# A change to a kernel

A Trainium2 kernel in raw Bass. Each change is traced through the code before it is run; then its result is given, and at the end why.

## The inputs

From the reference program:

~~~python
kernel_name = 'mk_lm_tower_d2_tok_ids1024_r4_b1ab86'
~~~

The reference program's inputs, by name, type and shape:

~~~text
x: int32 [2, 1024]
L0_tok_emb_weight: float32 [50257, 256]
L0_tok_lora_A: float32 [16, 50257]
L0_tok_lora_B: float32 [256, 16]
L0_attn_wq: float32 [256, 256]
L0_attn_bq: float32 [256]
L0_attn_wk: float32 [256, 256]
L0_attn_bk: float32 [256]
L0_attn_wv: float32 [256, 256]
L0_attn_bv: float32 [256]
L0_attn_wo: float32 [256, 256]
L0_attn_bo: float32 [256]
L0_attn_wi1: float32 [128, 256]
L0_attn_bi1: float32 [128]
L0_attn_wi2: float32 [1, 128]
L0_attn_bi2: float32 [1]
L0_ffn_gate_w: float32 [8, 256]
L0_ffn_expert_bias: float32 [8]
L0_ffn_w_up: float32 [8, 352, 256]
L0_ffn_w_down: float32 [8, 256, 352]
L0_ffn_shared_w_up: float32 [352, 256]
L0_ffn_shared_w_down: float32 [256, 352]
L1_attn_wq_lat: float32 [256, 64]
L1_attn_wk_lat: float32 [256, 64]
L1_attn_wv_lat: float32 [256, 64]
L1_attn_wq_heads: float32 [64, 256]
L1_attn_wk_heads: float32 [64, 256]
L1_attn_wv_heads: float32 [64, 256]
L1_attn_w_proj: float32 [256, 256]
L1_attn_b_proj: float32 [256]
L1_ffn_expert_sel: float32 [32, 256]
L1_ffn_keys: float32 [32, 256, 128]
L1_ffn_values: float32 [32, 128, 256]
~~~

## The kernel

This version passes the check below. Parts that the changes do not touch are left out, as marked.

~~~python
from contextlib import ExitStack
import concourse.bass as bass
from concourse import mybir
from concourse.bass import ds
F32 = mybir.dt.float32
F32R = mybir.dt.float32r
BF16 = mybir.dt.bfloat16
I32 = mybir.dt.int32
U32 = mybir.dt.uint32
ALU = mybir.AluOpType
ACT = mybir.ActivationFunctionType
AX = mybir.AxisListType
P = 128
B, S, D = 2, 1024, 256
N = B * S
NT = N // P
KD = D // P
QW = 512
NQ = N // QW
TQ = QW // P
R = 16
H, HD = 16, 16
G4 = 4
NU = B * H // G4
# ... lines 25 to 27 left out
QROWS = 96
E0, HID = 8, 352
HCH = [(c, min(P, HID - c)) for c in range(0, HID, P)]
# ... lines 31 to 36 left out
NXG, NY, NW, NYG = 4, 3, 3, 3
TOP0 = 2
SLOTS0 = (S * TOP0 // P + E0) * P
NQ0 = SLOTS0 // (2 * P)
# ... lines 41 to 43 left out
NPS = 4
# ... lines 45 to 48 left out
class Plan:
    def __init__(self, layer):
        self.layer = layer
        self.chunk = CK if layer == 0 else P
        self.nch = len(KCH) if layer == 0 else S // P
        if layer == 0:
            self.exps = [(qh, c, n, 0, QW) for qh in range(2) for c, (_, n) in enumerate(KCH)]
            self.maxes = [(qt, 0, TOPK, h, 1) for qt in range(S // P) for h in range(G4)]
            self.ahead = 7
        else:
            self.exps = []
            for qh, order in enumerate(((0, 3, 2, 1), (0, 7, 6, 5, 4, 3, 2, 1))):
                for c in order:
                    first = max(0, c * P - qh * QW)
                    self.exps.append((qh, c, P, first, QW - first))
            self.maxes = []
            for qt in range(S // P):
                for k0 in range(0, (qt + 1) * P, QW):
                    w = min(QW, (qt + 1) * P - k0)
                    per = min(G4, QW // w)
                    self.maxes += [(qt, k0, w, h, per) for h in range(0, G4, per)]
            self.ahead = 8
        self.ne, self.nm = len(self.exps), len(self.maxes)
        self.first = [min(g for g, e in enumerate(self.exps) if e[0] == qh) for qh in range(2)]
        self.last = [max(g for g, e in enumerate(self.exps) if e[0] == qh) for qh in range(2)]
        self.cuts = [g for g, e in enumerate(self.exps) if layer == 1 and e[1] * P >= e[0] * QW]
    def sequence(self):
        span = 3 * self.ne
        maxima = sorted([((v - 1) * span - self.ahead + i * span / self.nm, ("max", v, i))
                         for v in range(1, NU) for i in range(self.nm)] +
                        [(v * span - self.ahead + 1.5, ("maxrow", v)) for v in range(1, NU)])
        seq = [("max", 0, i) for i in range(self.nm)]
        early = [m for at, m in maxima if at < 0]
        seq += early[:2] + [("maxrow", 0)] + early[2:]
        for u in range(NU):
            for g in range(self.ne):
                rest = [("values", u, g - 1)] if g else [("values", u - 1, self.ne - 1)] if u else []
                if g == 1 and u:
                    rest.append(("turn", u - 1, 1))
                if g == self.last[0] + 2:
                    rest.append(("turn", u, 0))
                for k, part in enumerate(([("scores", u, g, 0)], [("scores", u, g, 1)], rest)):
                    slot = span * u + 3 * g + k
                    seq += part + [m for at, m in maxima if slot <= at < slot + 1]
        return seq + [("values", NU - 1, self.ne - 1), ("turn", NU - 1, 1)]
RINGED = ("max", "maxrow", "turn", "xot", "xpr", "xtr", "xgate", "xrank", "xeid",
          "sup", "sdn", "pt", "pu", "pd", "ytr", "lat", "pc", "vv", "fmax")
RING, WIDE = (4, 5, 7), (4, 5, 7, 0, 1, 2, 3, 6)
# ... lines 97 to 105 left out
def shared_steps(c):
    return [("sup", c, m) for m in range(len(HCH))] + [("sdn", c, half) for half in range(2)]
def pair_steps(qq):
    out = [("pt", *divmod(qq + 2, NQ0))] if qq + 2 < B * NQ0 else []
    if 0 <= qq + 1 < B * NQ0:
        out += [("pu", *divmod(qq + 1, NQ0), part) for part in range(2)]
    return out + ([("pd", *divmod(qq, NQ0))] if qq >= 0 else [])
def latent_steps(c):
    return [("ytr", c, k) for k in range(KD)] + [("lat", c, 0), ("lat", c, 1)] + \
        [("pc", 4 * c + i) for i in range(4)] + [("vv", c, 0), ("vv", c, 1)]
def norm_steps(b):
    return [("ystat", b, c, half) for c in range(2) for half in range(2)] + [("ysd", b)] + \
        [("ynorm", b, c, half) for c in range(2) for half in range(2)]
def middle():
    p1 = project_steps(1)
    at = [p1.index(x) for x in (("xpr", 1, 0, 0), ("xstat", 1, 0, 0), ("xstat", 1, 1, 0), ("xnorm", 1, 0, 0))]
    norms, columns = [x for x in p1[at[3]:] if x[0] == "xnorm"], [x for x in p1[at[3]:] if x[0] != "xnorm"]
    r0, r1 = route_steps(0), route_steps(1)
    shared, lat = [shared_steps(c) for c in range(NQ)], [latent_steps(c) for c in range(NQ)]
    up = len(HCH)
    out = [("left",)] + p1[:at[0]] + r0[:4] + p1[at[0]:at[0] + 1] + r0[4:6] + [("xrow", 0)] + p1[at[0] + 1:at[2]] + r0[6:]
    out += p1[at[2]:at[3]] + norms + shared[0][:up] + [("pw", q) for q in range(2)] + shared[1][:up] + shared[0][up:]
    out += columns + r1[:4] + shared[1][up:]
    for qq in range(-2, B * NQ0):
        out += pair_steps(qq)
        if qq == -2:
            out += r1[4:5]
        elif qq == -1:
# ... lines 134 to 152 stand in the diff
        out.append(s)
        out += seq[at + i * gap:at + (i + 1) * gap]
    return out + seq[at + len(steps) * gap:]
class Steps:
    def __init__(self, plan, parts):
        self.plan, self.all, self.where, self.count = plan, [], {}, {}
        k = 0
        for ring, seq in parts:
            cursor = 0
            for s in seq:
                at = None
                if s[0] in RINGED:
                    bank = ring[cursor % len(ring)]
                    cursor += 1
                    at = (k, bank, self.count.get(bank, 0))
                    self.count[bank] = at[2] + 1
                    k += 1
                self.all.append((*s, at))
                self.where[s] = at
    def bank_uses(self, step):
        _, bank, use = self.where[step]
        return bank, use + 1
    def last_maxes(self, v, kind, nm):
        last = {}
        for i in range(nm):
            bank, n = self.bank_uses(("max", v, i) if kind == "max" else (kind, i))
            last[bank] = n
        return last.items()
def lm_tower(nc, ids, table, loraB, wq, wk, wv, wo, wi1, wi2, bq, bk, bv, bo, bi1, bi2,
# ... lines 182 to 184 left out
    with ExitStack() as ctx:
        def sb(name, shape, dt=F32):
            return ctx.enter_context(nc.sbuf_tensor(name, shape, dt))
        def sem(name):
            return ctx.enter_context(nc.semaphore(name))
# ... lines 190 to 193 left out
        oN = sb("oN", [P, 8, NU, G4, HD])
        with ExitStack() as early:
            vaug = early.enter_context(nc.sbuf_tensor("vaug", [P, NU, 8, G4, 32], F32))
            arena = early.enter_context(nc.sbuf_tensor("arena", [P, 16384], F32))
        wbig = sb("wbig", [P, E1, 2 * D])
        tail = sb("tail", [P, 8192])
        ks = sb("ks", [P, 3, G4, S], BF16)
        qs = arena[:, 0:6144].bitcast(BF16).rearrange("p (a h t) -> p a h t", a=3, h=G4)
        pT = arena[:, 6144:10240].rearrange("p (a h t) -> p a h t", a=2, h=G4)
        oc = arena[:, 10240:11264].rearrange("p (a t) -> p a t", a=2)
        vst = arena[:, 11264:14336].rearrange("p (a c j r) -> p a c j r", a=3, c=8, j=G4)
        rows = arena[:, 0:NT * (D + R)].rearrange("p (t d) -> p t d", t=NT)
        aT = arena[0:R, 8192:8192 + N]
        oN_flat = oN[:].rearrange("p t u j r -> p (t u j r)")
        hi = oN_flat[:, 0:1024].rearrange("p (a t) -> p a t", a=2)
        sel = oN_flat[:, 1024:1024 + 8 * TOPK].rearrange("p (t k) -> p t k", t=8)
        xcT = oN_flat[:, 3480:3480 + KD * TOPK].rearrange("p (k n) -> p k n", k=KD)
        junk = qs[:, 2, :, :]
        junk_eq = arena[:, 13312:13824].bitcast(BF16).rearrange("p (b n) -> p b n", n=P)
        qf = arena[:, 6144:8192].rearrange("p (a t) -> p a t", a=NPS)
        rem = arena[:, 8192:10240].rearrange("p (a t) -> p a t", a=NPS)
        parts = arena[:, 10240:13312].bitcast(BF16).rearrange("p (a s t) -> p a s t", a=NPS, s=3)
        row = arena[:, 13824:15872].rearrange("p (b n) -> p b n", b=B)
# ... lines 217 to 225 stand in the diff
        hr0 = arena[:, 11456:12224].bitcast(BF16).rearrange("p (a m t) -> p a m t", a=2, m=3)
        hq0 = arena[:, 12224:12992].bitcast(BF16).rearrange("p (a m t) -> p a m t", a=2, m=3)
        xn_flat = xn[:].rearrange("p t d -> p (t d)")
        wpair = [w.bitcast(BF16).rearrange("p (i n) -> p i n", i=2) for w in
                 (arena[:, 13312:13312 + WCAT], arena[:, 13312 + WCAT:13312 + 2 * WCAT], xn_flat[:, 0:WCAT])]
        xg0 = oN_flat[:, 0:1024].bitcast(BF16).rearrange("p (a i d) -> p a i d", a=NXG, i=2)
        yg0 = oN_flat[:, 1792:3840].bitcast(BF16).rearrange("p (a k d) -> p a k d", a=8, k=TOP0)
        y0 = oN_flat[:, 1024:1792].bitcast(BF16).rearrange("p (a i d) -> p a i d", a=NY, i=2)
        xgT = tail[:, 0:1024].rearrange("p (a i k t) -> p a i k t", a=2, i=2, k=KD)
        hT = tail[:, 1024:1536].rearrange("p (a i t) -> p a i t", a=2, i=2)
        yb = tail[:, 1536:1536 + NY * 512].rearrange("p (a i d) -> p a i d", a=NY, i=2)
        wbuf = tail[:, 3072:3072 + NW * 1024].rearrange("p (a i n) -> p a i n", a=NW, i=2)
        ksf = ks[:].rearrange("p a h t -> p (a h t)").bitcast(F32)
        xg = ksf[:, 0:512 * NXG].rearrange("p (a i d) -> p a i d", a=NXG, i=2)
        xT_flat = xT[:].rearrange("p k n -> p (k n)")
        xTr = xT_flat[:, 0:2048].rearrange("p (k n) -> p k n", k=KD)
        slotted = xT_flat[:, 2048:3072].rearrange("p (t k e) -> p t k e", k=TOP1, e=E1)
        ger = xT_flat[:, 2048:2304].rearrange("p (t e) -> p t e", e=E1)
# ... lines 244 to 248 left out
        oTb = arena[:, 14336:16384].rearrange("p (a k t) -> p a k t", a=2, k=KD)
# ... lines 250 to 274 left out
        before = sb("before", [P, P])
# ... lines 276 to 282 left out
        impc = sb("impc", [P, B, 8])
# ... lines 284 to 326 left out
        qd = nc.dram_tensor("q_parts", [3, B, D, S], BF16, kind="Internal").ap()
        kd = nc.dram_tensor("k_parts", [3, B, D, S], BF16, kind="Internal").ap()
        xs_d = [nc.dram_tensor(f"sorted_x{g}", [n, D], F32, kind="Internal").ap() for g, n in enumerate(SLOTS)]
        w0_d = nc.dram_tensor("expert0_weights", [P, E0 * WCAT], BF16, kind="Internal").ap()
        xs0_d = [nc.dram_tensor(f"sorted0_x{b}", [SLOTS0, D], BF16, kind="Internal").ap() for b in range(B)]
        ys0_d = [nc.dram_tensor(f"sorted0_y{b}", [SLOTS0, D], BF16, kind="Internal").ap() for b in range(B)]
        ys_d = [nc.dram_tensor(f"sorted_y{g}", [n, D], F32, kind="Internal").ap() for g, n in enumerate(SLOTS)]
        ids_in, table_in = sem("ids_in"), [sem(f"rows_in{c}") for c in range(NQ)]
        w_emb, w_l0, w_l0b, w_proj_in, w_l1 = sem("w_emb"), sem("w_l0"), sem("w_l0b"), sem("w_proj_in"), sem("w_l1")
        w_moe, w_moeb, w0_cast = sem("w_moe"), sem("w_moeb"), sem("expert0_weights_cast")
        consts, ones_in = sem("consts"), sem("ones_ready")
# ... lines 338 to 347 left out
        pc_mm, pc_f, pc_12, pc_3 = sem("piece_mm"), sem("piece_f"), sem("piece_12"), sem("piece_3")
        pc_r = sem("piece_rest")
        pc_out = [sem(f"piece_out{a}") for a in range(NPS)]
# ... lines 351 to 359 left out
        mx_mm = [sem(f"ring_step{l}") for l in range(2)]
# ... lines 361 to 368 left out
        clear0, xrow_in, sc0_out = sem("sorted0_rows_cleared"), [sem(f"scaled_rows{k}") for k in range(TOP0)], [sem(f"rows0_scattered{b}") for b in range(B)]
        xg0_in = [sem(f"pair0_rows_in{a}") for a in range(NXG)]
        hs_f, hs_in, hr_in, hq_in = sem("shared_relu"), sem("shared_square"), sem("pair0_relu"), sem("pair0_square")
        y0_in, w0_in, y0_out = sem("pair0_result"), sem("pair0_weights"), [sem(f"pair0_stored{a}") for a in range(NY)]
# ... lines 373 to 381 left out
        PLANS = [Plan(0), Plan(1)]
        seq1 = PLANS[1].sequence()
        seq1 = [s for s in seq1 if s[:2] != ("max", 0)]
        seq1 = weave(seq1, seq1.index(("scores", NU - 1, 0, 0)), 1, project_steps(0) + route_steps(0))
        seq0 = PLANS[0].sequence()
        seq0 = weave(seq0, seq0.index(("scores", NU - 1, 0, 0)), 1, project_steps(0))
        STEPS = [Steps(PLANS[0], [(RING, seq0), (WIDE, middle())]),
                 Steps(PLANS[1], [(RING, seq1), (WIDE, [("left",)] + project_steps(1)), ((0, 1), route_steps(1))])]
        NPC0 = 12
# ... lines 391 to 399 left out
        def _(sp):
# ... lines 401 to 412 left out
            for i, w in enumerate((wq_lat, wk_lat, wv_lat, wv_lat)):
                sp.dma_start(wl_sb[:, :, i, :], kparts(w)).then_inc(w_l1, 16)
            for i, (w, r) in enumerate(((wq_heads, 0), (wk_heads, LAT), (wv_heads, 0))):
# ... lines 416 to 419 left out
            def store_pieces(first, n, where, base):
                for s in range(first, first + n):
                    sp.wait_ge(pc_3, s + 1)
                    sp.wait_ge(pc_12, s + 1)
                    dst, b, cg, c0, w = where(s - base)
                    sp.dma_start(dst[:, b, cg * P:(cg + 1) * P, c0:c0 + w].rearrange("s p t -> p s t"),
                                 parts[:, s % NPS, :, 0:w]).then_inc(pc_out[s % NPS], 16)
            def load(layer, u, a):
                nk = TOPK if layer == 0 else S
                for src, dst, sel_, w in ((qd, qs, QPART, S), (kd, ks, KPART, nk)):
                    for r, part in enumerate(sel_):
# ... lines 431 to 434 left out
            def load_group(u, r):
                for src, dst, sel_ in ((qd, qs, QPART), (kd, ks, KPART)):
                    rows_ = src[sel_[r]].rearrange("b (g j r) t -> (b g) r j t", g=G4, j=G4)
                    sp.dma_start(dst[16 * r:16 * r + 16, u, :, :], rows_[u]).then_inc(qk_in[1][u], 16)
            def pieces_stored(n):
                for a in range(NPS):
                    sp.wait_ge(pc_out[a], 16 * ((n - a + NPS - 1) // NPS))
# ... lines 442 to 452 left out
            def attention_dma(layer):
                steps = STEPS[layer]
                def mrow(u):
                    bank, n = steps.bank_uses(("maxrow", u))
                    sp.wait_ge(mx_free[layer][bank], n)
                    sp.dma_start(qs[QROWS:QROWS + 1, u % 3, :, :].rearrange("o h (q j) -> o (h q) j", j=P),
# ... lines 459 to 461 left out
                for v in range(2, NU):
# ... lines 463 to 467 left out
                mrow(NU - 1)
            def q0(i):
                b, i = divmod(i, 6)
                return (qd, b, i // 2, (i % 2) * QW, QW) if i < 4 else (kd, b, i - 4, 0, TOPK)
            store_pieces(0, NPC0 // B, q0, 0)
            first_loads(NPC0 // B)
            store_pieces(NPC0 // B, NPC0 // B, q0, 0)
            pieces_stored(NPC0)
# ... lines 476 to 478 left out
            for b in range(B):
# ... lines 480 to 483 left out
            sp.dma_start(shu_sb[:, :, :], kparts(sh_up)).then_inc(w_moe, 16)
            for m, (c, n) in enumerate(HCH):
                sp.dma_start(shd_sb[0:n, m, :], sh_down[c:c + n, :]).then_inc(w_moe, 16)
# ... lines 487 to 491 left out
            def load_pair0(b, q):
                qq = NQ0 * b + q
                if q == 0:
                    sp.wait_ge(sc0_out[b], 16 * NROW)
                if qq >= NXG:
                    b_, q_ = divmod(qq - NXG, NQ0)
                    sp.wait_ge(mx_mm[0], STEPS[0].where[("pt", b_, q_)][0] + 1)
                sp.dma_start(xg0[:, qq % NXG, :, :],
                             xs0_d[b][2 * P * q:2 * P * (q + 1), :].rearrange("(i p) d -> p i d", p=P))\
                  .then_inc(xg0_in[qq % NXG], 16)
            def store_pair0(b, q):
                qq = NQ0 * b + q
                sp.wait_ge(y0_in, qq + 1)
                sp.dma_start(ys0_d[b][2 * P * q:2 * P * (q + 1), :].rearrange("(i p) d -> p i d", p=P),
                             y0[:, qq % NY, :, :]).then_inc(y0_out[qq % NY], 16)
            bank, n = STEPS[0].bank_uses(("xot", 1, 1, KD - 1))
            sp.wait_ge(mx_free[0][bank], n)
            for qq in range(NXG):
                load_pair0(0, qq)
            for qq in range(B * NQ0):
                if qq + NXG < B * NQ0:
                    load_pair0(*divmod(qq + NXG, NQ0))
                store_pair0(*divmod(qq, NQ0))
            def q1(i):
# ... lines 516 to 529 stand in the diff
            sp.wait_ge(act_left, 5)
            for i in range(8):
                e = slice(i * E1 // 8, (i + 1) * E1 // 8)
                sp.dma_start(wbig[:, e, :], e_w[:, e, :]).then_inc(wbig_in, 16)
            def load_pair(q):
                g, j = PAIRS[q]
                if j == 0:
                    sp.wait_ge(sc_out[g], 16 * TOP1 * GROUPS[g][1])
                if q >= NXG:
                    sp.wait_ge(x_turned, q - NXG + 1)
                sp.dma_start(xg[:, q % NXG, :, :],
                             xs_d[g][2 * P * j:2 * P * (j + 1), :].rearrange("(i p) d -> p i d", p=P))\
                  .then_inc(xg_in[q % NXG], 16)
            def store_pair(q):
                g, j = PAIRS[q]
                sp.wait_ge(y_in, q + 1)
                sp.dma_start(ys_d[g][2 * P * j:2 * P * (j + 1), :].rearrange("(i p) d -> p i d", p=P),
                             yb[:, q % NY, :, :]).then_inc(y_out[q % NY], 16)
            for q in range(NXG):
# ... lines 549 to 564 left out
        def _(pool):
# ... lines 566 to 591 left out
            def add_bias(first, bias):
                for c in range(NQ):
# ... lines 594 to 597 left out
            def third_part(s, w):
                a = s % NPS
                pool.wait_ge(pc_12, s + 1)
                if s >= NPS:
                    pool.wait_ge(pc_out[a], 16 * (s // NPS))
                nc.gpsimd.tensor_tensor(parts[:, a, 2, 0:w], rem[:, a, 0:w], parts[:, a, 1, 0:w],
                                        ALU.subtract).then_inc(pc_3, 1)
            def second_part(s, w):
                a = s % NPS
                pool.wait_ge(pc_f, s + 1)
                if s >= NPS:
                    pool.wait_ge(pc_out[a], 16 * (s // NPS))
                link(nc.gpsimd.tensor_tensor(rem[:, a, 0:w], qf[:, a, 0:w], parts[:, a, 0, 0:w], ALU.subtract))
                nc.gpsimd.tensor_copy(parts[:, a, 1, 0:w], rem[:, a, 0:w]).then_inc(pc_12, 1)
            def attention_pool(layer):
                plan = PLANS[layer]
                ne, nch, keys, cuts = plan.ne, plan.nch, plan.chunk, plan.cuts
                def stage_values(u):
                    if u >= 2:
                        pool.wait_ge(p_free[layer], ne * (u - 2) + 2)
                    nc.gpsimd.tensor_copy(vst[0:keys, u % 3, 0:nch, :, :], vaug[0:keys, u, 0:nch, :, :])\
# ... lines 619 to 642 left out
                for what, *i, _ in STEPS[layer].all:
                    if what == "values":
# ... lines 645 to 647 left out
                        if g == 0 and u < NU - 1:
# ... lines 649 to 658 left out
            nc.gpsimd.memset(vaug[:], 1.0).then_inc(ones_in, 1)
            pool.wait_ge(ones_in, 1)
            nc.gpsimd.memset(ks[QROWS:QROWS + 1, :, :, :], -1.0).then_inc(ones_in, 1)
            pool.wait_ge(ones_in, 2)
            for s in range(NPC0):
                w = QW if s % 6 < 4 else TOPK
                second_part(s, w)
                third_part(s, w)
            nc.gpsimd.dma_start(w0_d, w_cat).then_inc(w0_cast, 16)
            for a in range(NPS):
                pool.wait_ge(pc_out[a], 16 * NPC0 // NPS)
# ... lines 670 to 678 left out
            def gather0(t):
                b = t // 8
                if t % 8 == 0:
                    for a in range(NY):
                        pool.wait_ge(y0_out[a], 16 * len(range(a, NQ0 * (b + 1), NY)))
                if t >= 8:
                    pool.wait_ge(comb0, t - 7)
                for k in range(TOP0):
                    nc.gpsimd.indirect_dma_start(
                        yg0[:, t % 8, k, :], None, ys0_d[b],
                        bass.IndirectOffsetOnAxis(posu[:, t, k:k + 1].bitcast(U32), 0))\
                      .then_inc(yg_in[t % 8], 16)
            def batch_bias(b):
                pool.wait_ge(x_norm[1], 4 * b + 4)
                for c in (2 * b, 2 * b + 1):
                    hc = h[:, c * TQ:(c + 1) * TQ, :]
                    nc.gpsimd.tensor_tensor(hc, hc, bp_sb[:].unsqueeze(1).broadcast_to([P, TQ, D]), ALU.add)\
                      .then_inc(biased, 1)
            pool.wait_ge(clear0, 16 * B)
            scatter0(0)
            scatter0(1)
            bank, n = STEPS[0].bank_uses(("xot", 1, 1, KD - 1))
            pool.wait_ge(mx_free[0][bank], n)
# ... lines 702 to 718 stand in the diff
            def gather(g):
                t0, n = GROUPS[g]
                for a in range(NY):
                    pool.wait_ge(y_out[a], 16 * len(range(a, GFIRST[g + 1], NY)))
                for t in range(t0, t0 + n):
                    if t >= NYG:
                        pool.wait_ge(combined, t - NYG + 1)
                    for k in range(TOP1):
                        nc.gpsimd.indirect_dma_start(
                            yg[:, t % NYG, k, :], None, ys_d[g],
                            bass.IndirectOffsetOnAxis(posu[:, t, k:k + 1].bitcast(U32), 0))\
                          .then_inc(yg_in[t % NYG], 16)
            for b in range(B):
                for t in range(8):
                    for k in range(TOP1):
                        scatter(b, t, k)
            bank, n = STEPS[1].bank_uses(("xot", 1, 1, KD - 1))
            pool.wait_ge(mx_free[1][bank], n)
# ... lines 737 to 739 left out
        def _(dve):
# ... lines 741 to 755 left out
            def normalize(i, c):
                dve.wait_ge(sd_in, 4 * i + c + 1)
                link(nc.vector.reciprocal(rstd[:], sd[:]))
                for t in range(TQ):
                    ins = nc.vector.tensor_scalar(xn[:, c * TQ + t, :], h[:, c * TQ + t, :], mv[:, t, 0:1],
                                                  rstd[:, t:t + 1], ALU.subtract, ALU.mult)
# ... lines 762 to 764 left out
            def attention_dve(layer):
                steps = STEPS[layer]
                free = mx_free[layer]
                def max_step(v, i, k, bank, of=layer):
                    nm = PLANS[of].nm
# ... lines 770 to 777 left out
                    if i < nm - 1:
                        return
                    for b, n in steps.last_maxes(v, "max" if of == layer else "fmax", nm):
# ... lines 781 to 800 left out
                def add_product(b, c, half, k, bank):
                    t0 = 8 * b + 4 * c + 2 * half
# ... lines 803 to 807 left out
                def statistics_of(i, b, c, half):
                    t0 = 4 * c + 2 * half
                    if i == 1:
                        dve.wait_ge(comb0, 8 * b + t0 + 2)
                    else:
                        bank, n = steps.bank_uses(("xpr", b, c, half))
# ... lines 814 to 818 left out
                def normalize_of(i, b, c, half):
                    if c == 0 and half == 0:
                        if i == 1:
                            dve.wait_ge(mx_mm[0], steps.where[("pd", B - 1, NQ0 - 1)][0] + 1)
                        dve.wait_ge(x_sd[i], b + 1)
                        link(nc.vector.reciprocal(rstd8, sd8))
                    for t in range(4 * c + 2 * half, 4 * c + 2 * half + 2):
                        ins = nc.vector.tensor_scalar(xn[:, 8 * b + t, :], h[:, 8 * b + t, :], mv8[:, t, 0:1],
                                                      rstd8[:, t:t + 1], ALU.subtract, ALU.mult)
# ... lines 828 to 866 left out
                def scan_ranks(b, k, bank):
                    hops = (1, 2, 4) if layer == 0 else (1, 2, 4, 8, 16)
                    last = r_scan[:, 1, :]
# ... lines 870 to 875 left out
                    for i, s in enumerate(hops):
                        x, y = r_scan[:, i % 2, :], r_scan[:, (i + 1) % 2, :]
                        link(nc.vector.tensor_tensor(y[:, 16:done], x[:, 16:done], x[:, 16 - s:done - s], ALU.add))
                    nc.vector.tensor_scalar(r_over[:, :, 0], last[:, 16:done], pidx, None, ALU.is_le, ALU.add,
                                            accum_out=eidc[:, b:b + 1]).then_inc(eidc_in[layer], 1)
                    nc.vector.scalar_tensor_tensor(r_base, last[:, 15:done - 1].unsqueeze(1).broadcast_to([P, 8, E]),
# ... lines 882 to 894 left out
                def shared_square(c, m, k, bank):
                    n = HCH[m][1]
                    dve.wait_ge(hs_f, 3 * c + m + 1)
                    x = hs[c % 2][0:n, m, :]
                    nc.vector.tensor_tensor(x, x, x, ALU.mult).then_inc(hs_in, 1)
                def shared_add(c, half, k, bank):
                    hc = h[:, 4 * c + 2 * half:4 * c + 2 * half + 2, :]
# ... lines 902 to 904 left out
                def pair_square(b, q, part):
                    qq = NQ0 * b + q
# ... lines 907 to 913 left out
                def pair_weights0(b, q):
                    qq = NQ0 * b + q
# ... lines 916 to 922 left out
                    if qq >= NW0:
                        b_, q_ = divmod(qq - NW0, NQ0)
                        dve.wait_ge(mx_mm[0], steps.where[("pd", b_, q_)][0] + 1)
                    for i in range(2):
                        e = dve.value_load(eidi[0:1, b, 2 * q + i:2 * q + i + 1], min_val=0, max_val=E0 - 1)
                        ins = nc.vector.tensor_copy(wpair[qq % NW0][:, i:i + 1, :], wcat[:, ds(e, 1), :])
                    ins.then_inc(w0_in, 1)
                def rows_by_gate(b):
                    if b:
                        dve.wait_ge(sc0_out[b - 1], 16 * NROW)
                    for t in range(8):
                        nc.vector.tensor_scalar(xrow[:, TOP0 * t, :], xn[:, 8 * b + t, :], gk0[:, 8 * b + t, 0:1], None,
                                                ALU.mult).then_inc(xrow_in[0], 1)
                def combine0(b, i):
                    t = 8 * b + i
                    bank, n = steps.bank_uses(("sdn", t // 4, (t // 2) % 2))
                    dve.wait_ge(free[bank], n)
                    dve.wait_ge(yg_in[t % 8], 16 * TOP0 * (t // 8 + 1))
                    link(nc.vector.tensor_tensor(h[:, t, :], yg0[:, t % 8, 0, :], h[:, t, :], ALU.add))
                    nc.vector.tensor_tensor(h[:, t, :], yg0[:, t % 8, 1, :], h[:, t, :], ALU.add).then_inc(comb0, 1)
# ... lines 943 to 955 stand in the diff
                            ps[:, bank, t * D:(t + 1) * D].rearrange("p (g j r) -> p g j r", g=G4, j=G4))
                    ins.then_inc(v_in, 1)
                    dve.wait_ge(v_in, 6 + 2 * c + half + 1)
                    dve.sem_inc(free[bank], 1)
                nc.vector.memset(r_scan[:, :, 0:16], 0.0)
                for what, *i, at in steps.all:
                    if what == "max":
                        max_step(*i, *at[:2])
                    elif what == "fmax":
                        max_step(0, *i, *at[:2], 1)
                    elif what == "maxrow":
                        max_row(*i, *at[:2])
                    elif what == "turn":
                        norm(*i, *at[:2])
                    elif what == "left":
                        bank, n = steps.bank_uses(("turn", NU - 1, 1))
                        dve.wait_ge(free[bank], n)
                        dve.sem_inc(dve_left, 1)
# ... lines 974 to 981 left out
                    elif what == "sdn":
# ... lines 983 to 987 left out
                    elif what == "pt" and i[0] * NQ0 + i[1] >= 2:
# ... lines 989 to 991 left out
                    elif what == "comb":
# ... lines 993 to 1009 left out
            for c in range(NQ):
                dve.wait_ge(table_in[c], 16 * TQ)
                dve.wait_ge(prod, c + 1)
                for half in range(2):
                    t0 = c * TQ + 2 * half
                    ins = nc.vector.scalar_tensor_tensor(
                        h[:, t0:t0 + 2, :], quad_banks(c)[:, 2 * half:2 * half + 2, :], 2.0,
# ... lines 1017 to 1026 left out
            for b in range(B):
# ... lines 1028 to 1059 left out
            dve.wait_ge(ones_in, 1)
            for b in range(B):
                for c, (_, n) in enumerate(KCH):
                    dve.wait_ge(v_mm, 3 * b + c + 1)
                    nc.vector.tensor_tensor(
                        vaug[0:n, 4 * b:4 * b + 4, c, :, 0:HD],
# ... lines 1066 to 1071 left out
            def pair_weights(q):
                g, j = PAIRS[q]
                if j == 0:
                    bank, n = STEPS[1].bank_uses(("xeid", g))
# ... lines 1076 to 1084 left out
            def combine(t):
                dve.wait_ge(yg_in[t % NYG], 16 * TOP0 * B + 16 * TOP1 * (t // NYG + 1))
# ... lines 1087 to 1103 left out
        def _(act):
# ... lines 1105 to 1107 left out
            def ln_columns(i, c):
                act.wait_ge(tr_mm, 4 * i + c + 1)
                nc.scalar.activation(xT[:, :, c * QW:(c + 1) * QW], ps[:, 4 + 2 * (c % 2):6 + 2 * (c % 2), :],
# ... lines 1111 to 1114 left out
            def piece(s, w, scale, bias):
                a = s % NPS
                act.wait_ge(pc_mm, s + 1)
                if s >= NPS:
                    act.wait_ge(pc_12, s - NPS + 1)
                    act.wait_ge(pc_out[a], 16 * (s // NPS))
                nc.scalar.activation(qf[:, a, 0:w], ps[:, s % 2, 0:w], ACT.Identity, bias=bias, scale=scale)
                nc.scalar.activation(parts[:, a, 0, 0:w], ps[:, s % 2, 0:w], ACT.Identity, bias=bias, scale=scale)\
                  .then_inc(pc_f, 1)
            def attention_act(layer):
                steps = STEPS[layer]
                plan, free = steps.plan, mx_free[layer]
                ne = plan.ne
                def evacuate(u, qh):
                    act.wait_ge(p_free[layer], ne * u + plan.last[qh] + 3)
                    nc.scalar.activation(oc[:, qh, :], ps[:, 6, :], ACT.Copy).then_inc(o_free[layer], 1)
                def probs(u, g, pair):
# ... lines 1132 to 1138 left out
                    if pair == 1:
                        if g == 0 and u > 0:
                            evacuate(u - 1, 1)
                        if g == plan.last[0] + 1:
# ... lines 1143 to 1149 left out
                def columns_half(b, c, kd, k, bank):
                    act.wait_ge(mx_mm[layer], k + 1)
                    if layer == 0:
                        dst = xT[:, kd, (2 * b + c) * QW:(2 * b + c + 1) * QW]
                    else:
                        dst = xTr[:, kd, c * QW:(c + 1) * QW]
# ... lines 1156 to 1172 left out
                def shared_relu(c, m, k, bank):
                    n = HCH[m][1]
                    act.wait_ge(mx_mm[0], k + 1)
                    nc.scalar.activation(hs[c % 2][0:n, m, :], ps[0:n, bank, :], ACT.Relu).then_inc(free[bank], 1)
                    act.wait_ge(free[bank], steps.where[("sup", c, m)][2] + 1)
# ... lines 1178 to 1182 left out
                def pair_relu(b, q, part, k, bank):
                    qq = NQ0 * b + q
# ... lines 1185 to 1192 left out
                def pair_result0(b, q, k, bank):
                    qq = NQ0 * b + q
# ... lines 1195 to 1201 left out
                def norm_columns(c, kd, k, bank):
                    act.wait_ge(mx_mm[0], k + 1)
                    nc.scalar.activation(xT[:, kd, c * QW:(c + 1) * QW], ps[:, bank, :], ACT.Copy)\
# ... lines 1205 to 1208 left out
                def piece_parts(q, k, bank):
                    s, a, scale = NPC0 + q, (NPC0 + q) % NPS, 0.25 if q % 4 < 2 else 1.0
                    act.wait_ge(mx_mm[0], k + 1)
                    act.wait_ge(pc_r, q - NPS + 1) if q >= NPS else act.wait_ge(pc_12, NPC0)
                    act.wait_ge(pc_out[a], 16 * (s // NPS))
                    nc.scalar.activation(qf[:, a, :], ps[:, bank, :], ACT.Copy, scale=scale)
                    nc.scalar.activation(parts[:, a, 0, :], ps[:, bank, :], ACT.Copy, scale=scale).then_inc(pc_f, 1)
                    act.wait_ge(pc_f, s + 1)
                    act.sem_inc(free[bank], 1)
                for what, *i, at in steps.all:
                    if what == "scores":
                        probs(*i)
                    elif what == "turn" and i == [NU - 1, 1]:
                        evacuate(NU - 1, 1)
                    elif what == "left":
                        act.wait_ge(o_free[layer], 1 + 2 * NU)
# ... lines 1225 to 1243 left out
                    elif what == "lat":
# ... lines 1245 to 1252 left out
            for c in range(NQ):
                act.wait_ge(aT_mm, c + 1)
                nc.scalar.activation(aT[:, c * QW:(c + 1) * QW], ps[0:R, 2 * (c % 2), :], ACT.Copy).then_inc(aT_sb, 1)
                if c:
                    ln_scalar(0, c - 1)
            ln_scalar(0, NQ - 1)
# ... lines 1259 to 1268 left out
            for c in range(NQ):
                if c + 1 < NQ:
                    hidden_importance(c + 1)
                act.wait_ge(imp_mm, c + 1)
                nc.scalar.activation(row[:, c // 2, (c % 2) * QW:(c % 2 + 1) * QW], ps[:, 4 + c, :],
                                     ACT.Identity, bias=bi2_sb[:]).then_inc(imp_in, 1)
            for b in range(B):
                for i in range(4):
                    piece(6 * b + i, QW, 0.25, bq4[:, i // 2:i // 2 + 1])
# ... lines 1278 to 1281 left out
            act.wait_ge(pc_f, NPC0)
            act.sem_inc(act_left, 1)
            attention_act(0)
            act.wait_ge(pc_12, NPC0 + 16)
# ... lines 1286 to 1314 left out
        def _(pe):
# ... lines 1316 to 1327 left out
            def pair_turn(q):
                pe.wait_ge(xg_in[q % NXG], 16 * (q // NXG + 1))
                if q < 2:
                    pe.wait_ge(mx_free[1][6 + q], STEPS[1].count[6 + q])
# ... lines 1332 to 1338 left out
            def pair_up(q):
                pe.wait_ge(x_cols, q + 1)
                pe.wait_ge(w_in, q + 1)
                if q < 2:
                    pe.wait_ge(mx_free[1][2 + q], STEPS[1].count[2 + q])
# ... lines 1344 to 1350 left out
            def pair_down(q):
                pe.wait_ge(h_in, q + 1)
                if q < 2:
                    pe.wait_ge(mx_free[1][4 + q], STEPS[1].count[4 + q])
# ... lines 1355 to 1360 left out
            def pairs(first, last):
                for q in range(first, last):
# ... lines 1363 to 1368 left out
            def attention_pe(layer):
                steps = STEPS[layer]
# ... lines 1371 to 1377 left out
                def scores(u, g, pair):
# ... lines 1379 to 1384 left out
                    for j in range(2):
                        hd = 2 * pair + j
                        mm = pe.matmul(ps[0:n, 2 * pair + j, 0:w], ks[0:QROWS + 1, a, hd, c * chunk:c * chunk + n],
                                       qs[0:QROWS + 1, a, hd, qh * QW + q0:qh * QW + q0 + w],
                                       start=True, stop=True)
                    mm.then_inc(st_mm[layer], 1)
                def values(u, g):
# ... lines 1392 to 1400 left out
                    for j in range(G4):
                        mm = pe.matmul(ps[32 * j:32 * j + 32, 6, q0:q0 + w], vst[0:n, a, c, j, :],
                                       pT[0:n, g % 2, j, 0:w], start=(g in plan.first), stop=(g in plan.last),
# ... lines 1404 to 1411 left out
                def max_scores(v, i, at, of=layer):
# ... lines 1413 to 1418 left out
                    for j in range(per):
                        mm = pe.matmul(ps[:, bank, j * w:(j + 1) * w], qs[0:QROWS, a, hd + j, qt * P:(qt + 1) * P],
                                       ks[0:QROWS, a, hd + j, k0:k0 + w], start=(j == 0),
# ... lines 1422 to 1442 left out
                def product(b, c, half, at):
                    if half == 0:
# ... lines 1445 to 1448 left out
                    for t in range(2):
                        for k in range(KD):
                            mm = pe.matmul(ps[:, bank, t * D:(t + 1) * D],
                                           oTb[:, c, k, (2 * half + t) * P:(2 * half + t + 1) * P],
# ... lines 1453 to 1493 left out
                def shared_up(c, m, at):
# ... lines 1495 to 1501 left out
                    for k in range(KD):
                        mm = pe.matmul(ps[0:n, bank, :], shu_sb[:, k, c0:c0 + n], xT[:, k, c * QW:(c + 1) * QW],
                                       start=(k == 0), stop=(k == KD - 1))
                    mm.then_inc(mx_mm[0], 1)
                def shared_down(c, half, at):
                    pe.wait_ge(hs_in, 3 * c + 3)
                    bank = ring_bank(at)
                    for t in range(2):
                        for m, (_, n) in enumerate(HCH):
                            tt = 2 * half + t
                            mm = pe.matmul(ps[:, bank, t * D:(t + 1) * D], hs[c % 2][0:n, m, tt * P:(tt + 1) * P],
                                           shd_sb[0:n, m, :], start=(m == 0), stop=(m == 2))
                    mm.then_inc(mx_mm[0], 1)
                def pair_turn0(b, q, at):
                    qq = NQ0 * b + q
# ... lines 1517 to 1523 left out
                def pair_up0(b, q, part, at):
                    qq = NQ0 * b + q
                    if part == 0:
                        pe.wait_ge(w0_in, qq + 1)
# ... lines 1528 to 1538 left out
                def pair_down0(b, q, at):
                    qq = NQ0 * b + q
                    pe.wait_ge(hq_in, 2 * qq + 2)
                    bank = ring_bank(at)
                    for i in range(2):
                        for m, (_, n) in enumerate(HCH):
# ... lines 1545 to 1554 left out
                def latent(c, i, at):
# ... lines 1556 to 1559 left out
                    for k in range(KD):
                        mm = pe.matmul(ps[:, bank, :], wl_sb[:, k, 2 * i:2 * i + 2, :].rearrange("p a l -> p (a l)"),
                                       xT[:, k, c * QW:(c + 1) * QW], start=(k == 0), stop=(k == KD - 1))
                    mm.then_inc(mx_mm[0], 1)
                def piece(q, at):
                    c, i = divmod(q, 4)
                    done, n = steps.bank_uses(("lat", c, 0))
                    pe.wait_ge(free[done], n)
                    bank = ring_bank(at)
                    pe.matmul(ps[:, bank, :], wh_sb[:, i // 2, (i % 2) * P:(i % 2 + 1) * P], latqk[:, c % 2, :],
                              start=True, stop=True).then_inc(mx_mm[0], 1)
                def value_rows(c, half, at):
                    done, n = steps.bank_uses(("lat", c, 1))
                    pe.wait_ge(free[done], n)
                    bank = ring_bank(at)
                    for t in range(2):
                        tt = 2 * half + t
                        mm = pe.matmul(ps[:, bank, t * D:(t + 1) * D], latv[:, c % 2, tt * P:(tt + 1) * P],
                                       wh_sb[:, 2, :], start=True, stop=True)
# ... lines 1579 to 1585 stand in the diff
                    if what == "scores":
                        scores(*i)
                    elif what == "values":
                        values(*i)
                    elif what == "max":
                        max_scores(*i, at)
                    elif what == "fmax":
                        max_scores(0, *i, at, 1)
                    elif what == "maxrow":
                        max_row(*i, at)
                    elif what == "turn":
                        turn(*i, at)
                    elif what == "left":
                        pe.wait_ge(p_in[layer], 2 * ne * NU)
                        pe.wait_ge(o_free[layer], 1 + 2 * NU)
                    elif what == "xot":
                        out_half(*i, at)
                    elif what == "xpr":
# ... lines 1604 to 1614 left out
                    elif what == "sdn":
# ... lines 1616 to 1624 left out
                    elif what == "lat":
# ... lines 1626 to 1632 left out
            for c in range(NQ):
# ... lines 1634 to 1647 left out
            transposes(0, NQ - 1)
# ... lines 1649 to 1651 left out
            for c in range(NQ + 1):
                if c < NQ:
# ... lines 1654 to 1656 left out
                    for k in range(KD):
                        mm = pe.matmul(ps[:, 2 + c % 2, :], wi1_sb[:, k, :], xT[:, k, c * QW:(c + 1) * QW],
# ... lines 1659 to 1665 left out
            for b in range(B):
                for i in range(4):
# ... lines 1668 to 1670 left out
                    for k in range(KD):
                        mm = pe.matmul(ps[:, s % 2, :], wq_sb[:, k, (i // 2) * P:(i // 2 + 1) * P],
                                       xT[:, k, b * S + (i % 2) * QW:b * S + (i % 2 + 1) * QW],
# ... lines 1674 to 1676 left out
                pe.wait_ge(imp_in, NQ)
# ... lines 1678 to 1690 left out
                for c, (c0, n) in enumerate(KCH):
# ... lines 1692 to 1702 left out
def kernel(x, L0_tok_emb_weight, L0_tok_lora_A, L0_tok_lora_B, L0_attn_wq, L0_attn_bq, L0_attn_wk, L0_attn_bk,
# ... lines 1704 to 1743 left out
    return r.results[0]["out"].reshape(B, S, D)
~~~

## The check

Each version is built for the chip and then run in the instruction-level simulator with its race detector on. The run must end, and the outputs must be finite and agree with the reference within bounds. A version can fail by a data race, a semaphore race, a deadlock, NaN or inf, wrong values, a read of memory that it has not written, or a refusal by the build. The simulator fills memory that was never written with NaN and refuses most reads of bytes that still belong to an earlier tile. The race detector takes semaphore waits and drains, with what follows from them, as order. Queue order serves between TensorE's matmuls and transposes, except in the row-tile case below; on another engine it does not order a compute instruction's write after an earlier compute instruction's read, whatever the distance. It also counts as data races, when nothing orders them, two engines on one PSUM bank and 32-partition quadrant, reads included; two matmuls from different row tiles of one tiling mode into one bank and quadrant; and two Pool instructions in which different Q7 cores both read or both write the same 16 partitions, the cores being counted from each operand's start partition. A wait on an engine's compute instruction covers its earlier compute instructions. Most reads of SBUF or PSUM bytes last written under another tensor's name are refused, padding included.

## Change 1, to the kernel above

~~~diff
--- before.py
+++ after.py
@@ -134,19 +134,19 @@
             out += r1[5:] + [("xrow", 1)]
         elif 0 <= qq - NQ0 - 3 < 8:
             out.append(("comb", 0, qq - NQ0 - 3))
-    out += norm_steps(0) + shared[2][:up] + shared[3][:up] + lat[0][:2] + shared[2][up:]
-    stats, last = [norm_steps(1)[2 * c:2 * c + 2] for c in range(2)], norm_steps(1)[4:]
+    firsts = [("fmax", i) for i in range(Plan(1).nm)]
+    out += norm_steps(0) + shared[2][:up] + lat[0][:2] + shared[3][:1] + lat[0][2:4] + shared[3][1:up]
+    out += lat[0][4:] + lat[1]
+    stats, last = norm_steps(1)[:4], norm_steps(1)[4:]
     for c in range(2):
+        out += shared[2 + c][up:]
         for half in range(2):
-            out += [("comb", 1, 4 * c + 2 * half + i) for i in range(2)] + stats[c][half:half + 1]
-        if c == 0:
-            out += lat[0][2:4] + shared[3][up:]
-    out += lat[0][4:] + last + lat[1] + lat[2]
-    firsts = [("fmax", i) for i in range(Plan(1).nm)]
-    out += lat[3][:4]
-    for n, s in enumerate(lat[3][4:]):
-        out += [s] + firsts[4 * n:4 * n + 4]
-    return out + firsts[4 * len(lat[3][4:]):]
+            out += [("comb", 1, 4 * c + 2 * half + i) for i in range(2)] + stats[2 * c + half:2 * c + half + 1]
+    out += last + lat[2][:4]
+    for s in lat[2][4:] + lat[3]:
+        out += [s] + firsts[:2]
+        firsts = firsts[2:]
+    return out + firsts
 def weave(seq, at, gap, steps):
     out = seq[:at]
     for i, s in enumerate(steps):
@@ -217,9 +217,10 @@
         latqk = arena[:, 13312:14336].rearrange("p (a t) -> p a t", a=2)
         latv = arena[:, 14336:15360].rearrange("p (a t) -> p a t", a=2)
         wcat = arena[:, 0:E0 * WCAT // 2].bitcast(BF16).rearrange("p (e n) -> p e n", e=E0)
-        shu_sb = arena[:, 5888:6592].rearrange("p (k f) -> p k f", k=KD)
-        shd_sb = arena[:, 6592:7360].rearrange("p (m d) -> p m d", m=3)
-        hs = [arena[:, 7360:8896].rearrange("p (m t) -> p m t", m=3),
+        later = vaug[:, NU // 2:NU, :, :, :].rearrange("p u c j r -> p (u c j r)")
+        shu_sb = later[:, 0:704].rearrange("p (k f) -> p k f", k=KD)
+        shd_sb = later[:, 704:1472].rearrange("p (m d) -> p m d", m=3)
+        hs = [later[:, 1472:3008].rearrange("p (m t) -> p m t", m=3),
               ks[:, 2, :, :].rearrange("p h t -> p (h t)").bitcast(F32)[:, 0:1536].rearrange("p (m t) -> p m t", m=3)]
         xrow = arena[:, 8896:10944].bitcast(BF16).rearrange("p (j d) -> p j d", j=NROW)
         xgT0 = arena[:, 10944:11456].bitcast(BF16).rearrange("p (a i k t) -> p a i k t", a=2, i=2, k=KD)
@@ -516,14 +517,12 @@
                 c, i = divmod(i, 4)
                 return (qd if i < 2 else kd, c // 2, i % 2, (c % 2) * QW, QW)
             store_pieces(NPC0, 8, q1, NPC0)
-            store_pieces(NPC0 + 8, 1, q1, NPC0)
             pieces_stored(NPC0 + 8)
-            sp.wait_ge(mx_mm[0], STEPS[0].where[("sdn", NQ - 1, 1)][0] + 1)
-            for r in range(6):
-                load_group(0, r)
-            store_pieces(NPC0 + 9, 7, q1, NPC0)
-            for r in range(6):
-                load_group(1, r)
+            sp.wait_ge(w0_in, B * NQ0)
+            for u in range(2):
+                for r in range(6):
+                    load_group(u, r)
+            store_pieces(NPC0 + 8, 8, q1, NPC0)
             pieces_stored(NPC0 + 16)
             attention_dma(1)
             sp.wait_ge(dve_left, 5)
@@ -702,17 +701,14 @@
             for t in range(NT):
                 gather0(t)
             pool.wait_ge(w_l1, 16 * 11)
-            for q in range(16):
-                third_part(NPC0 + q, QW)
-                if q == 3:
-                    pool.wait_ge(mx_mm[0], STEPS[0].where[("sdn", NQ - 1, 1)][0] + 1)
-                    pool.wait_ge(pc_3, NPC0 + 4)
-                    nc.gpsimd.memset(ks[QROWS:QROWS + 1, 2, :, :], -1.0).then_inc(ones_in, 1)
-                    pool.wait_ge(ones_in, 3)
-                elif q == 7:
-                    batch_bias(0)
-                elif q == 11:
-                    batch_bias(1)
+            batch_bias(0)
+            pool.wait_ge(mx_mm[0], STEPS[0].where[("sdn", NQ - 1, 1)][0] + 1)
+            nc.gpsimd.memset(later, 1.0).then_inc(ones_in, 1)
+            pool.wait_ge(ones_in, 3)
+            nc.gpsimd.memset(ks[QROWS:QROWS + 1, 2, :, :], -1.0).then_inc(ones_in, 1)
+            pool.wait_ge(ones_in, 4)
+            batch_bias(1)
+            pool.wait_ge(pc_3, NPC0 + 16)
             for a in range(NPS):
                 pool.wait_ge(pc_out[a], 16 * (NPC0 + 16) // NPS)
             attention_pool(1)
@@ -943,13 +939,17 @@
                 def rest_of_piece(q):
                     a = (NPC0 + q) % NPS
                     dve.wait_ge(pc_f, NPC0 + q + 1)
-                    dve.wait_ge(pc_3, NPC0 + q - NPS + 1)
                     nc.vector.tensor_tensor(rem[:, a, :], qf[:, a, :], parts[:, a, 0, :], ALU.subtract).then_inc(pc_r, 1)
                     dve.wait_ge(pc_r, q + 1)
                     nc.vector.tensor_copy(parts[:, a, 1, :], rem[:, a, :]).then_inc(pc_12, 1)
+                    dve.wait_ge(pc_12, NPC0 + q + 1)
+                    nc.vector.tensor_tensor(parts[:, a, 2, :], rem[:, a, :], parts[:, a, 1, :], ALU.subtract)\
+                      .then_inc(pc_3, 1)
                 def keep_values(c, half, k, bank):
                     n = 4 * c + 2 * half
                     dve.wait_ge(mx_mm[0], k + 1)
+                    if c == 2:
+                        dve.wait_ge(ones_in, 3)
                     for t in range(2):
                         ins = nc.vector.tensor_copy(
                             vaug[:, 4 * (n // 8):4 * (n // 8) + 4, n % 8 + t, :, 0:HD],
@@ -1579,7 +1579,7 @@
                     mm.then_inc(mx_mm[0], 1)
                 pe.sem_inc(p_free[layer], 2)
                 pe.sem_inc(o_free[layer], 1)
-                pe.wait_ge(ones_in, 2 + layer)
+                pe.wait_ge(ones_in, 2 + 2 * layer)
                 pe.wait_ge(w_l1, 16 * 11)
                 pe.wait_ge(w_proj_in, 16 * (1 + layer))
                 for what, *i, at in steps.all:
~~~

### Trace

1. Hunks in diff order.
 - `middle()`: `lat[0]` and `lat[1]` move before the batch 1 combines. `sdn` 2 and 3 stay next to their combines. `fmax` steps are spread two per step over `lat[2][4:] + lat[3]`.
 - Views: `shu_sb`, `shd_sb` and `hs[0]` move from `arena` 5888..8896 to `later`, the view of `vaug[:, 4:8]`.
 - SP: the `sdn` wait becomes `w0_in`. Both `load_group` calls precede the stores of pieces 8..15.
 - Pool: `third_part` goes for layer 1, a memset of `later` is added, and `ones_in` reaches 4.
 - DVE: it computes the third part and increments `pc_3`. `keep_values` waits `ones_in` 3 at `c == 2`.
 - PE: it waits `ones_in` 2 or 4.

2. Space in `later`. NU = 2*16/4 = 8, so `later` holds 4*8*4*32 = 4096 floats and the views end at 3008. The u slice is contiguous with c, j, r, so the rearrange is legal. The dtype stays F32 and the bytes stay under the name `vaug`.

3. Can the `shu_sb` DMA overwrite layer 0 values that Pool still reads? The last reader is `stage_values(7)`. The waits before the loads are left out. However, the old target 5888..7360 overlapped `pT[:,0]` (6144..8192), which PE reads in `values(7, 4)`, and the printed passing version is race-free there. That matmul consumes `vst` for u=7, which Pool copied from `vaug[7]`, so a wait that covers it covers Pool's read. `hs[0]` is first written after `left`, whose PE and ACT waits include `o_free` 1+2*NU.

4. Are the ones restored? The shared data destroys columns 16..31 of `vaug[:, 4:8]`. Pool waits `mx_mm[0]` for `("sdn", 3, 1)`, the last shared step in the new list. PE matmuls complete in order, so that covers every `sup` and `sdn` read. PE's `hs_in` wait of 12 covers the ACT and DVE accesses of `hs`. The memset then fills all 4096 floats. `keep_values` with c=0,1 writes `vaug[:, 0:4]`, outside it. With c=2,3 it writes `4:8`, and DVE waits `ones_in` 3 at c=2; c=3 follows that wait. The `ks` row 96 memset gives 4, the value PE awaits. The two memsets start at different partitions (0 and 96), with a wait of 3 between them and a wait of 4 before `batch_bias(1)`.

5. Step counts. `norm_steps` has 9 items: `[:4]` are the statistics and `[4:]` the rest, and `stats[2c+half]` picks each once. `lat` has 2+2+4+2 = 10 items. Plan(1).nm = 1+2+4+4+5+6+8+8 = 38; 16 steps take 32 `fmax` and 6 trail. All `shared[3]`, `lat` and `comb` items appear once. The last eight ring uses are `fmax` 30..37, one per WIDE bank, as before all `fmax`. Total ring uses and counts per bank are unchanged.

6. Data order of moved steps. `ytr(0)` and `ytr(1)` need batch 0 norms, which `norm_steps(0)` gives first. `ytr(2)` comes after `last`. `ytr` writes `xT` chunks whose `sup` readers precede them on PE; `sup(2)` and `sup(3)` precede `lat[2]`. `comb(1, 0..3)` waits the bank of `sdn(2,·)` and `comb(1, 4..7)` that of `sdn(3,·)`, each placed just ahead. The waits are `hs_in` 9 and 12, reached by then.

7. Do pieces 0..7 now collide with live shared or pair buffers? `qf` 6144..8192, `rem` 8192..10240 and `parts` 10240..13312 no longer meet shared data. `xgT0`, `hr0` and `hq0` (10944..12992) are finished by the last `pd`, and each `pc` matmul is later on PE; ACT waits its `mx_mm`. `xrow` is read by the scatters, which `load_pair0(1, 0)` waited through `sc0_out[1]` before PE could consume the pairs. `latqk` over `wpair` closes by PE completion order.

8. Third part on DVE. RAW: copy, then `dve.wait_ge(pc_12, NPC0 + q + 1)`, then subtract. WAR: the removed `pc_3` wait guarded `rem[:, a]`, and queue order on DVE gives nothing here. For q=4, a=0: DVE's read at q=0 increments `pc_3` to 13, SP waits 13 and stores, `pc_out[0]` reaches 64, ACT waits 16*(16//4)=64 and increments `pc_f` to 17, and DVE waits 17. That chain orders the new write after the old read. q=15 follows the same path with s=27, 16*6=96. `parts[:, a, 1]` is covered likewise, and `qf` by `pc_r`.

9. Is `pc_3` incremented by two engines unordered? Pool's twelve increments precede SP's `pieces_stored(NPC0)`, which precedes the layer 0 loads after it and so attention. DVE's thirteenth comes after `left`. No wait can be met by the wrong one.

10. SP loads. Groups 0 and 1 fill `qs` at arena 0..4096, under `wcat` (0..5888). `w0_in` reaches 24: two `pw` steps plus `pt` 2..23. It covers every DVE copy out of `wcat`. `pieces_stored(20)` waits 80 on each of four slots, which completes q and k of batch 0 in DRAM. Stores 8..15 go to batch 1, which is disjoint. `ks[:, 0:2]` does not hold `hs[1]`.

11. Later loads into `ks[:, 2]` lost the direct `sdn` wait. SP first passes `pieces_stored(28)`, and piece 15's matmul is after `sdn(3,1)` on PE, so the chain PE, ACT, DVE, `pc_3` covers the reads. The `junk` writes of `fmax` (if used) land over `wcat` 4096..5888; DVE awaits an `fmax` matmul that needs group 0, loaded after `w0_in` 24.

12. Deadlock. `fmax` 0 follows `pc` 8. Group 0 needs only pieces 0..7 and `w0_in`, all earlier. Piece 8 needs `pc_out[0]` 80 (s=16 stored); piece 12 needs s=20 stored, and SP is free after its loads. Pool's `gather0(15)` needs `comb0` 8, from batch 0 combines, and no longer blocks pieces 0..7. DVE's `vv(2,0)` needs the memset, which needs `gather0`, `x_norm` 4 and `sdn(3,1)`, all earlier. No cycle appears.

13. Layer 1 reuse. Pool waits `pc_3` 28 and every `pc_out` before writing `vst` over `parts` and `latqk`. ACT's writes of `pT` over `rem` follow scores that need the row 96 DMA, issued after `pieces_stored(28)`. `batch_bias(0)` waits `x_norm[1]` 4, after batch 0's last read of `h`.

14. Weighing. No printed line yields a fault. The riskiest new access is the shared data in `vaug[:, 4:8]`; the `sdn(3,1)` wait with the full memset, and DVE's `ones_in` 3, close it. The same-engine reuse of `rem` is next and closes through `pc_out`. Residual doubt lies in left-out waits. The forecast is a pass.

Verdict before the run: it passes the check (chance of passing: 82 in 100).

### Result

The version passed the check. It also gave the right result on a Trainium2 chip.

## Why change 1 passed

A near version read memory that it had not written, or went out of bounds:

~~~text
RuntimeError: Attempt to read data for sbuf tensor tail (id: 13) accessed memory that's potentially conflicting with
  - arena (line 197, 
~~~

From that version to this one:

~~~diff
--- before.py
+++ after.py
@@ -218,7 +218,8 @@
         latv = arena[:, 14336:15360].rearrange("p (a t) -> p a t", a=2)
         wcat = arena[:, 0:E0 * WCAT // 2].bitcast(BF16).rearrange("p (e n) -> p e n", e=E0)
-        shu_sb = tail[:, 4096:4800].rearrange("p (k f) -> p k f", k=KD)
-        shd_sb = tail[:, 4800:5568].rearrange("p (m d) -> p m d", m=3)
-        hs = [tail[:, 5568:7104].rearrange("p (m t) -> p m t", m=3),
+        later = vaug[:, NU // 2:NU, :, :, :].rearrange("p u c j r -> p (u c j r)")
+        shu_sb = later[:, 0:704].rearrange("p (k f) -> p k f", k=KD)
+        shd_sb = later[:, 704:1472].rearrange("p (m d) -> p m d", m=3)
+        hs = [later[:, 1472:3008].rearrange("p (m t) -> p m t", m=3),
               ks[:, 2, :, :].rearrange("p h t -> p (h t)").bitcast(F32)[:, 0:1536].rearrange("p (m t) -> p m t", m=3)]
         xrow = arena[:, 8896:10944].bitcast(BF16).rearrange("p (j d) -> p j d", j=NROW)
@@ -703,6 +704,8 @@
             batch_bias(0)
             pool.wait_ge(mx_mm[0], STEPS[0].where[("sdn", NQ - 1, 1)][0] + 1)
+            nc.gpsimd.memset(later, 1.0).then_inc(ones_in, 1)
+            pool.wait_ge(ones_in, 3)
             nc.gpsimd.memset(ks[QROWS:QROWS + 1, 2, :, :], -1.0).then_inc(ones_in, 1)
-            pool.wait_ge(ones_in, 3)
+            pool.wait_ge(ones_in, 4)
             batch_bias(1)
             pool.wait_ge(pc_3, NPC0 + 16)
@@ -946,4 +949,6 @@
                     n = 4 * c + 2 * half
                     dve.wait_ge(mx_mm[0], k + 1)
+                    if c == 2:
+                        dve.wait_ge(ones_in, 3)
                     for t in range(2):
                         ins = nc.vector.tensor_copy(
@@ -1575,5 +1580,5 @@
                 pe.sem_inc(p_free[layer], 2)
                 pe.sem_inc(o_free[layer], 1)
-                pe.wait_ge(ones_in, 2 + layer)
+                pe.wait_ge(ones_in, 2 + 2 * layer)
                 pe.wait_ge(w_l1, 16 * 11)
                 pe.wait_ge(w_proj_in, 16 * (1 + layer))
~~~

The easiest place to break is the new home of `shu_sb`, `shd_sb` and `hs[0]`. `vaug` and `arena` are opened under `early`, and `wbig` and `tail` are allocated after that block has closed, so they can take the same bytes.

The near version put the three views at `tail[:, 4096:7104]`. Its message says a read of `tail` met memory conflicting with `arena`. The check refuses most reads of bytes last written under another tensor's name. Which view and which earlier `arena` write met is not named; an overlap of `tail` with the upper part of `arena` is likely.

Here `later = vaug[:, NU // 2:NU, :, :, :]` keeps writer and reader under one name. The price is that 3008 of its 4096 floats are overwritten, among them ones in columns 16 to 31 that layer 1 values need. Pool waits for `("sdn", NQ - 1, 1)`, the last shared step, then runs `nc.gpsimd.memset(later, 1.0)`. DVE holds `keep_values` at `c == 2` with `dve.wait_ge(ones_in, 3)`, before the first write into `vaug[:, 4:8]`; c = 0 and 1 write only `vaug[:, 0:4]`. The `ks` row memset then gives 4, which PE awaits as `2 + 2 * layer`. Dropping one of these waits is not run.

The trace in hindsight. The forecast was right. Step 2 decided it with the bytes that stay under the name `vaug`, and step 4 closed the restoring of the ones. The trace did not mention that `tail` may share bytes with `arena`.

Step 4 is false in "destroys columns 16..31 of `vaug[:, 4:8]`". The views cover floats 0 to 3007 of 4096, all 32 columns: u = 4 and 5 whole, 960 of 1024 floats of u = 6, and nothing of u = 7. The full memset makes this harmless.

Step 3 rested on left-out waits before the weight loads, and steps 7, 10, 11 and 13 partly on left-out lines. The pass settles these doubts for the simulator, and the correct chip run gives the right result there.

To carry over. When scratch views move to another tensor, check which allocations may share its bytes and under which name they were last written. If the new home holds constants, check that they are restored after the last scratch read and before the next partial write.
